# A change to a kernel

A Trainium2 kernel in Tile for eight cores. Each change is traced through the code before it is run; then its result is given, and at the end why.

## The inputs

From the reference program:

~~~python
kernel_name = 'mk_flamingo_gated_d1_seqx_r4_4de3cc'
~~~

The reference program's inputs, by name, type and shape, before any split over the cores:

~~~text
x: bfloat16 [16, 256, 512]
ctx_2048: bfloat16 [16, 256, 512]
g_xattn: bfloat16 [1]
g_ffn: bfloat16 [1]
L0_xattn_Wh: bfloat16 [4, 128, 128]
L0_xattn_wg_w: bfloat16 [512, 512]
L0_xattn_wo_w: bfloat16 [512, 512]
L0_xattn_gn_gamma: bfloat16 [512]
L0_xattn_gn_beta: bfloat16 [512]
L0_ffn_gate_w: bfloat16 [8, 512]
L0_ffn_expert_gate: bfloat16 [8, 352, 512]
L0_ffn_expert_up: bfloat16 [8, 352, 512]
L0_ffn_expert_down: bfloat16 [8, 512, 352]
L0_ffn_shared_gate: bfloat16 [704, 512]
L0_ffn_shared_up: bfloat16 [704, 512]
L0_ffn_shared_down: bfloat16 [512, 704]
~~~

## The kernel

This version passes the check below.

~~~python
import numpy as np
import concourse.bass as bass
from concourse import mybir
from concourse.libnrt import PhysicalAddress, get_dma_mask_from_physical, logical_to_physical_core_id
F32 = mybir.dt.float32
BF = mybir.dt.bfloat16
ACT = mybir.ActivationFunctionType
OP = mybir.AluOpType
X = mybir.AxisListType.X
GROUPS = [list(range(8))]
C = 112
ET = mybir.EngineType
def input_shard_spec():
    return {}
def _decay_table():
    H, S = 4, 256
    gam = 1.0 - 2.0 ** (-5.0 - np.arange(H, dtype=np.float64))
    idx = np.arange(S, dtype=np.float64)
    expo = idx[None, :] - idx[:, None]
    D = np.where(expo[None] <= 0, gam[:, None, None] ** np.minimum(expo, 0)[None], 0.0)
    D = D / np.sqrt(D.sum(axis=-1))[:, None, :] / np.sqrt(128.0)
    t = D.reshape(H, 8, 32, 2, 128).transpose(1, 4, 0, 3, 2)
    return np.ascontiguousarray(t.reshape(8, 128, H * 2 * 32)).astype(np.float32)
def _consts():
    c = np.zeros((128, 128 * 3 + C), np.float32)
    c[:, 0:128] = np.eye(128)
    c[:, 128:256] = np.triu(np.ones((128, 128)), 1)
    c[:, 256:384] = 1.0
    c[:, 384:] = np.arange(C)[None, :]
    return c
def kernel(tc, ins, outs):
    nc = tc.nc
    out = outs[0]
    x8 = ins["x"].rearrange("(r b) s d -> r (b s) d", r=8)
    xq = ins["x"].rearrange("(j b) (r s) d -> r b s j d", b=4, r=8)
    ctx = ins["ctx_2048"].rearrange("b s d -> (b s) d")
    eg = ins["L0_ffn_expert_gate"].rearrange("e i h -> (e i) h")
    eu = ins["L0_ffn_expert_up"].rearrange("e i h -> (e i) h")
    ed = ins["L0_ffn_expert_down"].rearrange("e h i -> (e h) i")
    table = nc.inline_tensor(_decay_table(), name="decay_table")
    consts_d = nc.inline_tensor(_consts(), name="small_consts")
    pid = nc.gpsimd.partition_id()
    with tc.sbuf_pool(name="cst", bufs=1) as cst, tc.sbuf_pool(name="wts", bufs=1) as wts, \
            tc.sbuf_pool(name="pha", bufs=1) as pa, tc.psum_pool(name="ps", bufs=2) as ps:
        cons = cst.tile([128, 384 + C], BF, name="cons")
        ident, tri, ones, iota = cons[:, 0:128], cons[:, 128:256], cons[:, 256:384], cons[:, 384:384 + C]
        g2b = cst.tile([128, 2], BF, name="g2b")
        tg = cst.tile([128, 2], F32, name="tg")
        gnv = cst.tile([8, 128], BF, name="gnv")
        gb = cst.tile([128, 8], F32, name="gb")
        gamf, betf = gb[:, 0:4], gb[:, 4:8]
        ones512 = cst.tile([128, 128], BF, name="ones512")
        nc.vector.memset(ones512[:], 1.0 / 512)
        mhalf = cst.tile([128, 4], F32, name="mhalf")
        gw = cst.tile([8, 512], BF, name="gw")
        gwT = cst.tile([128, 4, 8], BF, name="gwT")
        x1 = cst.tile([128, 4, 512], F32, name="x1")
        hT = cst.tile([128, 4, 512], BF, name="hT")
        wgT_a = wts.tile([128, 4, 8 * 352], BF, name="wge")
        wuT_a = wts.tile([128, 4, 8 * 352], BF, name="wue")
        wdT_a = wts.tile([128, 3, 8 * 512], BF, name="wde")
        wgT_e, wuT_e, wdT_e = ([w[:, :, e * n:(e + 1) * n] for e in range(8)] for w, n in ((wgT_a, 352), (wuT_a, 352), (wdT_a, 512)))
        wgT_s = wts.tile([128, 4, 704], BF, name="wgs")
        wuT_s = wts.tile([128, 4, 704], BF, name="wus")
        wdT_s = wts.tile([128, 6, 512], BF, name="wds")
        def mi(dt=F32, shape=(128, 512)):
            return ps.tile(list(shape), dt, name="mi", tag="mi", bufs=2)
        xs = pa.tile([128, 4, 512], BF, name="xs")
        Wh = pa.tile([128, 4, 128], BF, name="Wh")
        wg = pa.tile([128, 4, 512], BF, name="wg", tag="wg")
        wo = pa.tile([128, 4, 512], BF, name="wo")
        mask = pa.tile([128, 256], F32, name="mask")
        cN = pa.tile([128, 32, 512], BF, name="cN", tag="V")
        pct_cm = tc.sbuf_pool(name="pct", bufs=1)
        pct = pct_cm.__enter__()
        xb = pct.tile([128, 4, 512], BF, name="xb")
        cT = pct.tile([128, 4, 512], BF, name="cT")
        def load_cn(i0, i1):
            for i in range(i0, i1, 4):
                nc.sync.dma_start(out=cN[:, i:i + 4, :], in_=ctx[i * 128:(i + 4) * 128, :].rearrange("(j p) d -> p j d", p=128))
        nc.gpsimd.dma_start(out=cons[:], in_=consts_d[:, :])
        nc.sync.dma_start(out=Wh[:], in_=ins["L0_xattn_Wh"].rearrange("h d e -> d h e"))
        pid_sp = nc.sync.partition_id()
        for j in range(0, 4, 2):
            nc.sync.dma_start(out=xb[:, j:j + 2, :], in_=x8[bass.ds(pid_sp, 1), j * 128:(j + 2) * 128, :].rearrange("o (j p) d -> (o p) j d", p=128))
        nc.gpsimd.dma_start(out=mask[:], in_=table[bass.ds(pid, 1), :, :].rearrange("o p f -> (o p) f"))
        for b in range(4):
            nc.sync.dma_start(out=xs[b * 32:(b + 1) * 32, :, :], in_=xq[bass.ds(pid_sp, 1), b, :, :, :].rearrange("o s j d -> (o s) j d"))
        nc.sync.dma_start_transpose(out=cT[:], in_=ctx[bass.ds(pid_sp * 512, 512), :])
        nc.sync.dma_start(out=wg[:], in_=ins["L0_xattn_wg_w"].rearrange("(k p) j -> p k j", p=128))
        load_cn(0, 16)
        def load_ffn():
            nc.sync.dma_start_transpose(out=wgT_s[:], in_=ins["L0_ffn_shared_gate"][:, :])
            nc.sync.dma_start_transpose(out=wuT_s[:], in_=ins["L0_ffn_shared_up"][:, :])
            nc.sync.dma_start_transpose(out=wdT_s[:, 0:5, :], in_=ins["L0_ffn_shared_down"][:, 0:640])
            nc.sync.dma_start_transpose(out=wdT_s[:, 5:6, :], in_=ins["L0_ffn_shared_down"][:, 576:704])
            for e in range(4):
                nc.sync.dma_start_transpose(out=wgT_a[:, :, e * 704:(e + 1) * 704], in_=eg[e * 704:(e + 1) * 704, :])
                nc.sync.dma_start_transpose(out=wuT_a[:, :, e * 704:(e + 1) * 704], in_=eu[e * 704:(e + 1) * 704, :])
                nc.sync.dma_start_transpose(out=wdT_a[:, 0:2, e * 1024:(e + 1) * 1024], in_=ed[e * 1024:(e + 1) * 1024, 0:256])
                nc.sync.dma_start_transpose(out=wdT_a[:, 2:3, e * 1024:(e + 1) * 1024], in_=ed[e * 1024:(e + 1) * 1024, 224:352])
        sched = tc.manual_schedule(engines={ET.PE, ET.DVE, ET.Activation, ET.Pool})
        sched.__enter__()
        warm = cst.tile([128, 1], F32, name="warm")
        nc.vector.memset(warm[:], 0.0)
        nc.scalar.activation(warm[:], warm[:], ACT.Silu)
        nc.scalar.dma_start(out=gnv[0:4, :], in_=ins["L0_xattn_gn_gamma"].rearrange("(k p) -> k p", p=128))
        nc.scalar.dma_start(out=gnv[4:8, :], in_=ins["L0_xattn_gn_beta"].rearrange("(k p) -> k p", p=128))
        nc.scalar.dma_start(out=gw[:], in_=ins["L0_ffn_gate_w"][:, :])
        nc.scalar.dma_start(out=g2b[:, 0:1], in_=ins["g_xattn"].rearrange("(o n) -> o n", o=1).to_broadcast([128, 1]))
        nc.scalar.dma_start(out=g2b[:, 1:2], in_=ins["g_ffn"].rearrange("(o n) -> o n", o=1).to_broadcast([128, 1]))
        nc.vector.memset(mhalf[:], -0.5)
        nc.vector.memset(ones512[:], 1.0 / 512)
        scx = pct.tile([128, 8, 8, 32], BF, name="scx")
        scr = pct.tile([128, 8, 256], BF, name="scr")
        AT = pa.tile([128, 8, 32], BF, name="AT")
        AT2 = AT[:].rearrange("p a s -> p (a s)")
        def scores(h):
            sc = ps.tile([128, 2, 256], F32, name="sc", tag="vg", bufs=3)
            for tt in range(2):
                for b in range(2):
                    nc.tensor.matmul(sc[:, tt, :], lhsT=cT[:, h, b * 256 + tt * 128:b * 256 + tt * 128 + 128], rhs=qT[:, h, b * 256:b * 256 + 256],
                                     start=(b == 0), stop=(b == 1))
            for tt in range(2):
                (nc.vector.tensor_copy if h % 2 else nc.scalar.copy)(scx[:, :, h * 2 + tt, :], sc[:, tt, :].rearrange("p (r s) -> p r s", r=8))
        xl = pa.tile([128, 4, 512], BF, name="xl", tag="xlw")
        xlT = pa.tile([128, 4, 512], BF, name="xlT", tag="xlT")
        xbl = pct.tile([128, 4, 512], BF, name="xbl")
        xbT = pct.tile([128, 4, 512], BF, name="xbT")
        st = pa.tile([128, 4, 6], F32, name="st", bufs=2)
        def norm_stats(src, n):
            mv = pa.tile([128, 4, 2], F32, name=f"mv{n}")
            rs = pa.tile([128, 4], F32, name=f"rs{n}")
            def stat(j):
                nc.vector.bn_stats(st[:, j, :], src[:, j, :])
                nc.vector.bn_aggr(mv[:, j, :], st[:, j, :])
                if j % 2:
                    js = slice(j - 1, j + 1)
                    nc.vector.tensor_scalar(rs[:, js], mv[:, js, 1], 1e-5, None, OP.add)
                    nc.gpsimd.tensor_tensor(rs[:, js], rs[:, js], mhalf[:, js], OP.pow)
            return mv, rs, stat
        def norm_apply(src, dst, mr):
            for j in range(4):
                nc.vector.tensor_scalar(dst[:, j, :], src[:, j, :], mr[0][:, j, 0:1], mr[1][:, j:j + 1], OP.subtract, OP.mult)
        def norm_transpose(src, dst, eng):
            for h in range(4):
                tp = mi(BF)
                for j in range(4):
                    nc.tensor.transpose(tp[:, j * 128:(j + 1) * 128], src[:, j, h * 128:(h + 1) * 128], ident)
                (nc.vector.tensor_copy if eng[h] else nc.scalar.copy)(dst[:, h, :], tp[:])
        whT = pa.tile([128, 4, 128], BF, name="whT")
        Mh = pa.tile([128, 4, 128], BF, name="Mh")
        qT = pa.tile([128, 4, 512], BF, name="qT", tag="qT")
        warm_src = pct.tile([128, 512], BF, name="warm_src")
        nc.vector.memset(warm_src[:], 0.0)
        def keep_warm(n):
            wp = ps.tile([128, 512], F32, name="wp", tag="y", bufs=1)
            for _ in range(n):
                nc.tensor.matmul(wp[:], lhsT=ones512[:], rhs=warm_src[:], start=True, stop=True)
        wsum = pa.tile([128, 4], F32, name="wsum")
        Wm = pa.tile([128, 4, 128], BF, name="Wm")
        nc.vector.reduce_sum(wsum[:], Wh[:], axis=X)
        for h in range(4):
            nc.vector.tensor_scalar(Wm[:, h, :], ones512[:], wsum[:, h:h + 1], None, OP.mult)
        keep_warm(5)
        tp = mi(BF)
        for h in range(4):
            nc.tensor.transpose(tp[:, h * 128:(h + 1) * 128], Wh[:, h, :], ident)
        nc.scalar.copy(whT[:].rearrange("p h e -> p (h e)"), tp[:])
        mp = mi()
        for h in range(4):
            nc.tensor.matmul(mp[:, h * 128:(h + 1) * 128], lhsT=whT[:, h, :], rhs=whT[:, h, :], start=True, stop=True)
        nc.scalar.copy(Mh[:].rearrange("p h e -> p (h e)"), mp[:])
        keep_warm(2)
        mvb, rsb, stat_b = norm_stats(xb, "b")
        for j in range(4):
            stat_b(j)
        norm_apply(xb, xbl, (mvb, rsb))
        nc.scalar.activation(tg[:], g2b[:], ACT.Tanh)
        tp = mi(BF, (128, 40))
        nc.tensor.transpose(tp[:, 0:8], gnv[:], cons[0:8, 0:8])
        for k in range(4):
            nc.tensor.transpose(tp[:, 8 + k * 8:16 + k * 8], gw[:, k * 128:(k + 1) * 128], cons[0:8, 0:8])
        nc.scalar.copy(gb[:], tp[:, 0:8])
        nc.scalar.copy(gwT[:].rearrange("p k e -> p (k e)"), tp[:, 8:40])
        keep_warm(5)
        ccs_cm = tc.collective(replica_groups=GROUPS, shared_outs=[scr[:]], sems=1)
        ccs = ccs_cm.__enter__()
        msum = pa.tile([128, 3, 4], F32, name="msum")
        mvs = pa.tile([128, 2, 2], F32, name="mvs")
        junk = pct.tile([128, 512], BF, name="junk", bufs=2)
        for j in (2, 3):
            nc.scalar.activation(junk[:], xs[:, j, :], ACT.Identity, accum_out=msum[:, 0, j:j + 1])
        nc.vector.tensor_scalar(msum[:, 0, 2:4], msum[:, 0, 2:4], -1.0 / 512, None, OP.mult)
        for j in (2, 3):
            nc.scalar.activation(junk[:], xs[:, j, :], ACT.Square, bias=msum[:, 0, j:j + 1], accum_out=msum[:, 1, j:j + 1])
        norm_transpose(xbl, xbT, (1, 1, 1, 1))
        keep_warm(1)
        for h in range(4):
            qp = mi()
            nc.tensor.matmul(qp[:], lhsT=Mh[:, h, :], rhs=xbT[:, h, :], start=True, stop=True)
            nc.scalar.copy(qT[:, h, :], qp[:])
            if h < 2:
                keep_warm(1)
        for j in range(2):
            nc.vector.bn_stats(st[:, j, :], xs[:, j, :])
            nc.vector.bn_aggr(mvs[:, j, :], st[:, j, :])
        nc.vector.tensor_scalar(msum[:, 0, 0:2], mvs[:, :, 0], -1.0, None, OP.mult)
        nc.vector.tensor_scalar(msum[:, 2, 0:2], mvs[:, :, 1], 1e-5, None, OP.add)
        nc.vector.tensor_scalar(msum[:, 2, 2:4], msum[:, 1, 2:4], 1.0 / 512, 1e-5, OP.mult, OP.add)
        nc.gpsimd.tensor_tensor(msum[:, 2, :], msum[:, 2, :], mhalf[:], OP.pow)
        def norm_seq(j):
            nc.vector.tensor_scalar(xl[:, j, :], xs[:, j, :], msum[:, 0, j:j + 1], msum[:, 2, j:j + 1], OP.add, OP.mult)
        scores(0)
        norm_seq(0)
        norm_seq(1)
        scores(1)
        norm_seq(2)
        keep_warm(1)
        scores(2)
        scores(3)
        norm_seq(3)
        keep_warm(3)
        inc = ccs.remote_dma_broadcast_einops(scr[:], scx[:].rearrange("p r a s -> p r (a s)"), remote_sem=ccs.sems[0], rearrange="R p S f -> S p R f")
        ccs.wait_inc(ccs.sems[0], inc, acquire=[scr[:]])
        ccs_cm.__exit__(None, None, None)
        nc.vector.memset(cN[:, 16:32, 0:1], 0.0)
        nc.vector.memset(wo[:, :, 0:1], 0.0)
        nc.sync.dma_start(out=wo[:], in_=ins["L0_xattn_wo_w"].rearrange("(k p) j -> p k j", p=128))
        load_cn(16, 32)
        load_ffn()
        norm_transpose(xl, xlT, (0, 1, 0, 1))
        wT = pa.tile([128, 4, 512], BF, name="wT", tag="xlw")
        bW = pa.tile([128, 4, 512], BF, name="bW")
        def gate_w(j):
            wp = mi()
            for k in range(4):
                nc.tensor.matmul(wp[:], lhsT=wg[:, k, j * 128:(j + 1) * 128], rhs=xlT[:, k, :], start=(k == 0), stop=(k == 3))
            wr = pa.tile([128, 512], BF, name="wr", bufs=2)
            nc.scalar.activation(wr[:], wp[:], ACT.Relu)
            return wr
        def gate_scale(j, wr):
            nc.vector.tensor_scalar(wT[:, j, :], wr[:], gamf[:, j:j + 1], None, OP.mult)
            nc.vector.tensor_scalar(bW[:, j, :], wr[:], betg[:, j:j + 1], None, OP.mult)
        betg = cst.tile([128, 4], F32, name="betg")
        nc.vector.tensor_scalar(betg[:], betf, tg[:, 0:1], None, OP.mult)
        for j in range(2):
            gate_scale(j, gate_w(j))
        sc = ps.tile([128, 256], F32, name="scs", tag="y", bufs=1)
        for r in range(8):
            nc.tensor.matmul(sc[:], lhsT=ident, rhs=scr[:, r, :], start=(r == 0), stop=(r == 7))
        am = pct.tile([128, 256], F32, name="am")
        am1 = pct.tile([128, 256], F32, name="am1")
        nc.vector.tensor_tensor(am[:], sc[:], mask[:], OP.mult)
        nc.vector.tensor_scalar(am1[:], am[:], 1.0, None, OP.max)
        nc.vector.scalar_tensor_tensor(AT2, am[:], -1.0, am1[:], OP.mult, OP.max)
        for j in range(2, 4):
            gate_scale(j, gate_w(j))
        def base_mm(j):
            bp = ps.tile([128, 512], F32, name="bp", tag="oa" if j % 2 else "y", bufs=1 + j % 2)
            for k in range(4):
                nc.tensor.matmul(bp[:], lhsT=bW[:, k, j * 128:(j + 1) * 128], rhs=wo[:, k, :], start=(k == 0), stop=False)
            nc.tensor.matmul(bp[:], lhsT=ident, rhs=xs[:, j, :], start=False, stop=True)
            return bp
        oso = [pa.tile([128, 2, 4, 256], BF, name="oso", tag="qT"), pa.tile([128, 2, 4, 256], BF, name="oso1")]
        us = {}
        def attend_u(hf):
            for hp in range(2):
                uT = ps.tile([128, 2, 256], F32, name="uT", tag="oa", bufs=2)
                for hi in range(2):
                    h = hp * 2 + hi
                    for b in range(8):
                        for tt in range(2):
                            nc.tensor.matmul(uT[:, hi, b * 32:(b + 1) * 32], lhsT=cN[:, (hf * 8 + b) * 2 + tt, h * 128:(h + 1) * 128],
                                             rhs=AT[:, h * 2 + tt, :], start=(tt == 0), stop=(tt == 1))
                u = pa.tile([128, 2, 256], BF, name="u", bufs=2)
                (nc.vector.tensor_copy if hp and not hf else nc.scalar.copy)(u[:], uT[:])
                us[hf, hp] = u
        def attend_o(hf):
            Os, Oq = oso[hf][:, 0, :, :], oso[hf][:, 1, :, :]
            oTs = []
            for hp in range(2):
                oT = ps.tile([128, 2, 256], F32, name="oT", tag="vg", bufs=3)
                for hi in range(2):
                    nc.tensor.matmul(oT[:, hi, :], lhsT=Wh[:, hp * 2 + hi, :], rhs=us[hf, hp][:, hi, :], start=True, stop=True)
                oTs.append(oT)
            mu = mi(F32, (128, 256))
            for h in range(4):
                nc.tensor.matmul(mu[:], lhsT=Wm[:, h, :], rhs=us[hf, h // 2][:, h % 2, :], start=(h == 0), stop=(h == 3))
            mus = pa.tile([128, 256], F32, name="mus")
            nc.scalar.copy(mus[:], mu[:])
            for hp in range(2):
                hs = slice(hp * 2, hp * 2 + 2)
                nc.vector.tensor_tensor(Os[:, hs, :], oTs[hp][:], mus[:].rearrange("p (o t) -> p o t", o=1).to_broadcast([128, 2, 256]), OP.subtract)
                nc.scalar.activation(Oq[:, hs, :], Os[:, hs, :], ACT.Square, scale=1.0 / 64.0)
        G2 = pa.tile([128, 2, 4, 256], BF, name="G2", tag="wg")
        def center_g(hf):
            cs = slice(hf * 256, hf * 256 + 256)
            for hp in range(2):
                hs = slice(hp * 2, hp * 2 + 2)
                nc.vector.tensor_tensor(G2[:, hf, hs, :], oso[hf][:, 0, hs, :], wT[:, hs, cs], OP.mult)
        gst = [pa.tile([128, 3, 2], F32, name=f"gst{i}") for i in range(2)]
        rs2 = [pa.tile([128, 2], F32, name=f"rs2{i}") for i in range(2)]
        st2 = [pa.tile([128, 2, 6], F32, name=f"st2{i}") for i in range(2)]
        mv2 = [pa.tile([128, 2, 2], F32, name=f"mv2{i}") for i in range(2)]
        def stats(hf):
            Oq = oso[hf][:, 1, :, :]
            sp = mi(F32, (128, 2))
            for j in range(2):
                for h in range(4):
                    nc.tensor.matmul(sp[:, j:j + 1], lhsT=Oq[:, h, j * 128:(j + 1) * 128], rhs=ones[:, 0:1],
                                     start=(h == 0), stop=(h == 3))
            g = gst[hf]
            nc.vector.tensor_scalar(g[:, 0, :], sp[:], 4096.0 / 512, 1e-3, OP.mult, OP.add)
            nc.gpsimd.tensor_tensor(g[:, 1, :], g[:, 0, :], mhalf[:, 0:2], OP.pow)
        def project(hf, j):
            p1 = mi() if hf else ps.tile([128, 512], F32, name="p1", tag="vg", bufs=3)
            for k in range(4):
                nc.tensor.matmul(p1[:], lhsT=G2[:, hf, k, j * 128:(j + 1) * 128], rhs=wo[:, k, :], start=(k == 0), stop=(k == 3))
            return p1
        def residual(hf, j, p1):
            jj = hf * 2 + j
            if j == 0:
                nc.vector.tensor_scalar(gst[hf][:, 2, :], gst[hf][:, 1, :], tg[:, 0:1], None, OP.mult)
            nc.vector.scalar_tensor_tensor(x1[:, jj, :], p1[:], gst[hf][:, 2, j:j + 1], base[jj], OP.mult, OP.add)
            nc.vector.bn_stats(st2[hf][:, j, :], x1[:, jj, :])
            nc.vector.bn_aggr(mv2[hf][:, j, :], st2[hf][:, j, :])
            nc.vector.tensor_scalar(rs2[hf][:, j:j + 1], mv2[hf][:, j, 1:2], 1e-5, None, OP.add)
            nc.gpsimd.tensor_tensor(rs2[hf][:, j:j + 1], rs2[hf][:, j:j + 1], mhalf[:, 0:1], OP.pow)
        base = [x1[:, j, :] for j in range(4)]
        def base_part(j):
            bp = base_mm(j)
            nc.scalar.copy(x1[:, j, :], bp[:])
        hh = pa.tile([128, 4, 512], BF, name="hh", tag="xlT")
        def norm2(hf, j):
            jj = hf * 2 + j
            nc.vector.tensor_scalar(hh[:, jj, :], x1[:, jj, :], mv2[hf][:, j, 0:1], rs2[hf][:, j:j + 1], OP.subtract, OP.mult)
        def transpose_hh(hf, j):
            jj = hf * 2 + j
            tp = mi(BF)
            for h in range(4):
                nc.tensor.transpose(tp[:, h * 128:(h + 1) * 128], hh[:, jj, h * 128:(h + 1) * 128], ident)
            (nc.scalar.copy if j else nc.vector.tensor_copy)(hT[:, :, jj * 128:(jj + 1) * 128], tp[:].rearrange("p (h t) -> p h t", h=4))
        attend_u(0)
        attend_o(0)
        base_part(0)
        base_part(1)
        center_g(0)
        stats(0)
        p1 = [project(0, 0), project(0, 1)]
        attend_u(1)
        residual(0, 0, p1[0])
        residual(0, 1, p1[1])
        norm2(0, 0)
        base_part(2)
        transpose_hh(0, 0)
        norm2(0, 1)
        base_part(3)
        transpose_hh(0, 1)
        pct_cm.__exit__(None, None, None)
        with tc.sbuf_pool(name="pm", bufs=1) as pm:
            cwb = pm.tile([128, 4, 8], BF, name="cwb")
            Ph = [pa.tile([128, 2, 8, C], BF, name="Ph", tag="bW"), None]
            Pw = [pa.tile([128, 2, 8, C], BF, name="Pw0", tag="qT"), None]
            fullest = pm.tile([1, 3], F32, name="fullest")
            fullest_i = pm.tile([1, 1], mybir.dt.int32, name="fullest_i")
            S = {}
            rt = {}
            bc = lambda a: a.to_broadcast([128, 2, 8])
            def logits_mm(hf):
                j0 = hf * 2
                lp = mi(F32, (128, 2, 8))
                for j in range(2):
                    for k in range(4):
                        nc.tensor.matmul(lp[:, j, :], lhsT=hT[:, k, (j0 + j) * 128:(j0 + j + 1) * 128], rhs=gwT[:, k, :], start=(k == 0), stop=(k == 3))
                r = pm.tile([128, 6, 2, 8], F32, name="r", bufs=2)
                lg, tt_, ee, sel, posm, m8 = (r[:, i, :, :] for i in range(6))
                selb = pm.tile([128, 2, 8], BF, name="selb", bufs=2)
                rt[hf] = (lg, tt_, ee, sel, posm, m8, selb)
                nc.vector.tensor_copy(lg, lp[:])
                for j in range(2):
                    nc.vector.max(m8[:, j, :], lg[:, j, :])
                nc.vector.tensor_tensor(sel, lg, bc(m8[:, :, 1:2]), OP.is_ge)
                nc.vector.tensor_copy(selb[:], sel)
                nc.vector.tensor_tensor(lg, lg, bc(m8[:, :, 0:1]), OP.subtract)
                nc.scalar.activation(tt_, lg, ACT.Tanh, scale=0.5)
                nc.vector.tensor_scalar(posm, sel, -1024.0, 1024.0, OP.mult, OP.add)
            def slots(hf):
                lg, tt_, ee, sel, posm, m8, selb = rt[hf]
                pp = mi(F32, (128, 3, 8))
                nc.tensor.matmul(pp[:, 0, :], lhsT=tri, rhs=selb[:, 0, :], start=True, stop=True)
                nc.tensor.matmul(pp[:, 1, :], lhsT=ones, rhs=selb[:, 0, :], start=True, stop=False)
                nc.tensor.matmul(pp[:, 1, :], lhsT=tri, rhs=selb[:, 1, :], start=False, stop=True)
                for j in range(2):
                    nc.tensor.matmul(pp[:, 2, :], lhsT=ones, rhs=selb[:, j, :], start=(j == 0), stop=(j == 1))
                nc.vector.tensor_tensor(posm, posm, pp[:, 0:2, :], OP.add)
                nc.vector.tensor_reduce(fullest[0:1, hf:hf + 1], pp[0:1, 2, :], axis=X, op=OP.max)
                if hf:
                    nc.vector.tensor_tensor(fullest[0:1, 2:3], fullest[0:1, 0:1], fullest[0:1, 1:2], OP.max)
                    nc.vector.tensor_copy(fullest_i[0:1, :], fullest[0:1, 2:3])
            def one_hot(hf, i):
                posm = rt[hf][4]
                j, e0 = i % 2, i // 2 * 4
                nc.vector.tensor_tensor(Ph[hf][:, j, e0:e0 + 4, :], posm[:, j, e0:e0 + 4].rearrange("p (e o) -> p e o", o=1).to_broadcast([128, 4, C]),
                                        iota.rearrange("p (o c) -> p o c", o=1).to_broadcast([128, 4, C]), OP.is_equal)
            def weights(hf):
                lg, tt_, ee, sel, posm, m8, selb = rt[hf]
                ss = pm.tile([128, 2, 2], F32, name="ss", bufs=2)
                nc.vector.tensor_scalar(ee, tt_, -1.0, 1.0, OP.mult, OP.add)
                nc.vector.tensor_scalar(tt_, tt_, 1.0, None, OP.add)
                nc.vector.reciprocal(ee, ee)
                nc.vector.tensor_tensor(ee, ee, tt_, OP.mult)
                nc.vector.reduce_sum(ss[:, :, 0], ee, axis=X)
                nc.vector.tensor_tensor(ee, ee, sel, OP.mult)
                nc.vector.reduce_sum(ss[:, :, 1], ee, axis=X)
                nc.vector.scalar_tensor_tensor(ss[:, :, 1], ss[:, :, 0], 1e-20, ss[:, :, 1], OP.mult, OP.add)
                nc.vector.reciprocal(ss[:, :, 1], ss[:, :, 1])
                nc.vector.tensor_tensor(cwb[:, hf * 2:hf * 2 + 2, :], ee, bc(ss[:, :, 1:2]), OP.mult)
            def weigh(hf, q):
                for j in range(2):
                    nc.gpsimd.tensor_tensor(Pw[hf][:, j, q * 4:q * 4 + 4, :], Ph[hf][:, j, q * 4:q * 4 + 4, :],
                                            cwb[:, hf * 2 + j, q * 4:q * 4 + 4].rearrange("p (e o) -> p e o", o=1).to_broadcast([128, 4, C]), OP.mult)
            def scatter_mat(hf, q):
                s4 = pm.tile([128, 4, 256], BF, name="S", bufs=4)
                tp = mi(BF, (128, 4, 256))
                for e in range(4):
                    for j in range(2):
                        nc.tensor.transpose(tp[0:C, e, j * 128:(j + 1) * 128], Pw[hf][:, j, q * 4 + e, :], ident)
                nc.scalar.copy(s4[0:C, :, :], tp[0:C, :, :])
                S[hf, q] = s4
            ob = [pm.tile([128, 2, 512], BF, name=f"ob{i}") for i in range(2)]
            ev = pa.tile([128, 8, 2048], BF, name="ev", tag="V")
            acc = {}
            I0S = [0, 128, 256, 384, 512, 576]
            def shared_m(a, m, hf, c0, n):
                gu = ps.tile([128, 512], F32, name="gu", tag="vg", bufs=3)
                s = pm.tile([128, 256], BF, name="s", bufs=2)
                if m == 4:
                    for k in range(4):
                        nc.tensor.matmul(gu[:, 0:n], lhsT=wcomb[:, k, :], rhs=hT[:, k, hf * 256 + c0:hf * 256 + c0 + n], start=(k == 0), stop=(k == 3))
                    nc.scalar.activation(s[64:128, 0:n], gu[0:64, 0:n], ACT.Silu)
                    nc.vector.tensor_tensor(a[0:64, m, c0:c0 + n], s[64:128, 0:n], gu[64:128, 0:n], OP.mult)
                    return
                for half, w in ((0, wgT_s), (1, wuT_s)):
                    for k in range(4):
                        nc.tensor.matmul(gu[:, half * 256 + c0:half * 256 + c0 + n], lhsT=w[:, k, I0S[m]:I0S[m] + 128],
                                         rhs=hT[:, k, hf * 256 + c0:hf * 256 + c0 + n], start=(k == 0), stop=(k == 3))
                nc.scalar.activation(s[:, 0:n], gu[:, c0:c0 + n], ACT.Silu)
                nc.vector.tensor_tensor(a[:, m, c0:c0 + n], s[:, 0:n], gu[:, 256 + c0:256 + c0 + n], OP.mult)
            def shared_down(a, j, dst, start, stop, d0=0, d1=512):
                for m in range(6):
                    nc.tensor.matmul(dst[:, 0:d1 - d0], lhsT=a[:, m, j * 128:(j + 1) * 128], rhs=wdT_s[:, m, d0:d1], start=start and m == 0, stop=stop and m == 5)
            def new_acc(hf):
                acc[hf] = [ps.tile([128, 512], F32, name="acc", tag="oa", bufs=2) for _ in range(2)]
            def leftovers():
                cwo = pm.tile([128, 4, 8], F32, name="cwo")
                for hf in range(2):
                    sel, posm = rt[hf][3], rt[hf][4]
                    o = cwo[:, hf * 2:hf * 2 + 2, :]
                    nc.vector.scalar_tensor_tensor(o, posm, float(C), sel, OP.is_ge, OP.mult)
                    nc.vector.tensor_tensor(o, o, cwb[:, hf * 2:hf * 2 + 2, :], OP.mult)
                    nc.vector.tensor_scalar(o, o, tg[:, 1:2], None, OP.mult)
                with tc.For_i(0, 8) as e:
                    a = pm.tile([128, 3, 512], BF, name="a", bufs=2)
                    s = pa.tile([128, 4, 512], BF, name="s_all", tag="qT")
                    for m, i0 in enumerate([0, 128, 224]):
                        gp, up = (ps.tile([128, 512], F32, name="gu", tag="vg", bufs=3) for _ in range(2))
                        for p_, w in ((gp, wgT_a), (up, wuT_a)):
                            for k in range(4):
                                nc.tensor.matmul(p_[:], lhsT=w[:, k, bass.ds(e * 352 + i0, 128)], rhs=hT[:, k, :], start=(k == 0), stop=(k == 3))
                        nc.scalar.activation(s[:, m, :], gp[:], ACT.Silu)
                        nc.vector.tensor_tensor(a[:, m, :], s[:, m, :], up[:], OP.mult)
                    for jj in range(4):
                        yp = mi()
                        for m in range(3):
                            n = 96 if m == 1 else 128
                            nc.tensor.matmul(yp[:], lhsT=a[0:n, m, jj * 128:(jj + 1) * 128], rhs=wdT_a[0:n, m, bass.ds(e * 512, 512)],
                                             start=(m == 0), stop=(m == 2))
                        nc.vector.scalar_tensor_tensor(x1[:, jj, :], yp[:], cwo[:, jj, bass.ds(e, 1)], x1[:, jj, :], OP.mult, OP.add)
            xes, gus, aes, yes = {}, {}, {}, {}
            def r_gather(hf, e):
                xp = mi(F32, (128, 4 * C))
                for c in range(4):
                    for j in range(2):
                        nc.tensor.matmul(xp[:, c * C:(c + 1) * C], lhsT=hh[:, hf * 2 + j, c * 128:(c + 1) * 128],
                                         rhs=Ph[hf][:, j, e, :], start=(j == 0), stop=(j == 1))
                xe = pm.tile([128, 4, C], BF, name="xe", bufs=2)
                nc.vector.tensor_copy(xe[:].rearrange("p c n -> p (c n)"), xp[:])
                xes[hf, e] = xe
            def r_gateup(hf, e):
                xe = xes.pop((hf, e))
                gp, up = (ps.tile([128, 3 * C], F32, name="gu", tag="vg", bufs=3) for _ in range(2))
                s = pm.tile([128, 3 * C], BF, name="se", bufs=2)
                ae = pm.tile([128, 3 * C], BF, name="ae", bufs=2)
                for p_, w in ((gp, wgT_e[e]), (up, wuT_e[e])):
                    for m, i0 in enumerate([0, 128, 224]):
                        for k in range(4):
                            nc.tensor.matmul(p_[:, m * C:(m + 1) * C], lhsT=w[:, k, i0:i0 + 128], rhs=xe[:, k, :], start=(k == 0), stop=(k == 3))
                    if p_ is gp:
                        nc.scalar.activation(s[:], gp[:], ACT.Silu)
                nc.vector.tensor_tensor(ae[:], s[:], up[:], OP.mult)
                aes[hf, e] = ae
            def r_down(hf, e):
                ae = aes.pop((hf, e))
                yp = ps.tile([128, 512], F32, name="yp", tag="y", bufs=1)
                for m in range(3):
                    n = 96 if m == 1 else 128
                    nc.tensor.matmul(yp[0:C, :], lhsT=ae[0:n, m * C:(m + 1) * C], rhs=wdT_e[e][0:n, m, :], start=(m == 0), stop=(m == 2))
                ye = pm.tile([128, 512], BF, name="ye", bufs=2)
                nc.scalar.copy(ye[0:C, :], yp[0:C, :])
                yes[hf, e] = ye
            def r_scatter(hf, e, start, stop):
                ye = yes.pop((hf, e))
                for j in range(2):
                    nc.tensor.matmul(acc[hf][j][:], lhsT=S[hf, e // 4][0:C, e % 4, j * 128:(j + 1) * 128], rhs=ye[0:C, :],
                                     start=start, stop=stop or (hf == 1 and j == 1 and e == 7))
            def finish_tile(hf, j, d0=0, d1=512):
                nc.vector.scalar_tensor_tensor(ob[hf][:, j, d0:d1], acc[hf][j][:, d0:d1], tg[:, 1:2], x1[:, hf * 2 + j, d0:d1], OP.mult, OP.add)
            pieces_out = [(ob[0][:].rearrange("p j d -> p (j d)"), 0, 1024), (ob[1][:, 0, 0:256], 1024, 1280), (ob[1][:, 0, 256:512], 1280, 1536),
                          (ob[1][:, 1, 0:256], 1536, 1792), (ob[1][:, 1, 256:512], 1792, 2048)]
            def send_all(cc):
                for arm in tc.SwitchCoreId([ET.Pool]):
                    first = arm.logical - arm.logical % 8
                    phys = [logical_to_physical_core_id(first + r, arm.node_id_4, trn_type="TRN2") for r in range(8)]
                    rank = arm.logical % 8
                    to = PhysicalAddress.from_phys(phys[0])
                    counts = [bin(get_dma_mask_from_physical(p, phys[0])).count("1") for p in phys]
                    for k, (src, c0, c1) in enumerate(pieces_out):
                        cc.remote_dma(ev[:, rank, c0:c1], src, remote_sem=cc.sems[k], pid=to.pnc, routing_id=arm.pa.rid,
                                      dma_engine_mask=get_dma_mask_from_physical(phys[rank], phys[0]))
                    if rank == 0:
                        for k, (src, c0, c1) in enumerate(pieces_out):
                            cc.wait_inc(cc.sems[k], sum(counts), acquire=[ev[:, :, c0:c1]])
            def store(jj, d0=0, d1=512):
                for b4 in range(4):
                    nc.sync.dma_start(out=out[jj * 4 + b4, :, d0:d1].rearrange("(r s) d -> s r d", r=8),
                                      in_=ev[b4 * 32:(b4 + 1) * 32, :, jj * 512 + d0:jj * 512 + d1])
            wcomb = pm.tile([128, 4, 128], BF, name="wcomb")
            nc.scalar.copy(wcomb[:, :, 0:64], wgT_s[:, :, 512:576])
            nc.scalar.copy(wcomb[:, :, 64:128], wuT_s[:, :, 512:576])
            logits_mm(0)
            a0 = pm.tile([128, 6, 256], BF, name="a", bufs=2)
            nc.gpsimd.memset(a0[64:128, 4, :], 0.0)
            attend_o(1)
            shared_m(a0, 0, 0, 0, 256)
            slots(0)
            for m in range(1, 5):
                shared_m(a0, m, 0, 0, 256)
                one_hot(0, m - 1)
            shared_m(a0, 5, 0, 0, 256)
            center_g(1)
            weights(0)
            weigh(0, 0)
            weigh(0, 1)
            r_gather(0, 0)
            new_acc(0)
            shared_down(a0, 0, acc[0][0], True, False)
            r_gather(0, 1)
            shared_down(a0, 1, acc[0][1], True, False)
            stats(1)
            r_gateup(0, 0)
            scatter_mat(0, 0)
            Ph[1] = pm.tile([128, 2, 8, C], BF, name="P1", tag="P")
            seq = [(hf, e) for hf in range(2) for e in range(8)]
            n = len(seq)
            for i in range(n + 1):
                if i == 3:
                    transpose_hh(1, 1)
                if i + 2 < n:
                    r_gather(*seq[i + 2])
                if i + 1 < n:
                    r_gateup(*seq[i + 1])
                if i < n:
                    r_down(*seq[i])
                if i == n - 1:
                    a1 = pm.tile([128, 6, 256], BF, name="a", bufs=2)
                    nc.gpsimd.memset(a1[64:128, 4, :], 0.0)
                    shared_m(a1, 0, 1, 0, 128)
                if i >= 1:
                    hf, e = seq[i - 1]
                    if (hf, e) == (1, 0):
                        new_acc(1)
                    if i == n:
                        shared_m(a1, 1, 1, 0, 128)
                        shared_m(a1, 2, 1, 0, 128)
                    r_scatter(hf, e, start=(hf == 1 and e == 0), stop=(hf == 0 and e == 7))
                    if (hf, e) == (0, 7):
                        for j in range(2):
                            finish_tile(0, j)
                if i == 0:
                    scatter_mat(0, 1)
                    residual(1, 0, project(1, 0))
                elif i == 1:
                    residual(1, 1, project(1, 1))
                    norm2(1, 0)
                elif i == 2:
                    norm2(1, 1)
                    transpose_hh(1, 0)
                elif i == 3:
                    logits_mm(1)
                elif i == 4:
                    cc_cm = tc.collective(replica_groups=GROUPS, shared_outs=[ev[:]], sems=5)
                    cc = cc_cm.__enter__()
                    slots(1)
                    for q in range(2):
                        one_hot(1, q)
                elif i == 5:
                    for q in range(2, 4):
                        one_hot(1, q)
                    weights(1)
                    Pw[1] = pa.tile([128, 2, 8, C], BF, name="Pw1", tag="xlw")
                    weigh(1, 0)
                    weigh(1, 1)
                elif i == 6:
                    most = nc.values_load(fullest_i[0:1, 0:1], min_val=0, max_val=256)
                    with tc.If(most > C):
                        leftovers()
                elif i == 7:
                    scatter_mat(1, 0)
                elif i == 8:
                    scatter_mat(1, 1)
            nc.vector.scalar_tensor_tensor(x1[:, 3, :], acc[1][1][:], tg[:, 1:2], x1[:, 3, :], OP.mult, OP.add)
            for m in range(3, 6):
                shared_m(a1, m, 1, 0, 128)
            shared_m(a1, 0, 1, 128, 128)
            shared_m(a1, 1, 1, 128, 128)
            shared_down(a1, 0, acc[1][0], False, True)
            finish_tile(1, 0, 0, 256)
            finish_tile(1, 0, 256, 512)
            for m in range(2, 6):
                shared_m(a1, m, 1, 128, 128)
            for d0 in (0, 256):
                dp = mi(F32, (128, 256))
                shared_down(a1, 1, dp, True, True, d0, d0 + 256)
                nc.vector.scalar_tensor_tensor(ob[1][:, 1, d0:d0 + 256], dp[:], tg[:, 1:2], x1[:, 3, d0:d0 + 256], OP.mult, OP.add)
            send_all(cc)
            with tc.If(pid_sp == 0):
                store(0)
                store(1)
                for jj in (2, 3):
                    store(jj, 0, 256)
                    store(jj, 256, 512)
            cc_cm.__exit__(None, None, None)
            sched.__exit__(None, None, None)
~~~

## The check

Each version is built for the chip and then run in the instruction-level simulator with its race detector on. The run must end, and the outputs must be finite and agree with the reference within bounds. A version can fail by a data race, a semaphore race, a deadlock, NaN or inf, wrong values, a read of memory that it has not written, or a refusal by the build. The simulator fills memory that was never written with NaN and refuses most reads of bytes that still belong to an earlier tile. Tile gives a tile its slot at its first write; tiles of one tag take their slots in the order in which the code first writes them, while other ready work may be reordered; a deadlock over slots is found when the kernel is built.

## Change 1, to the kernel above

~~~diff
--- before.py
+++ after.py
@@ -8,7 +8,7 @@
 OP = mybir.AluOpType
 X = mybir.AxisListType.X
 GROUPS = [list(range(8))]
-C = 112
+C = 104
 ET = mybir.EngineType
 def input_shard_spec():
     return {}
@@ -257,7 +257,7 @@
         for j in range(2, 4):
             gate_scale(j, gate_w(j))
         def base_mm(j):
-            bp = ps.tile([128, 512], F32, name="bp", tag="oa" if j % 2 else "y", bufs=1 + j % 2)
+            bp = ps.tile([128, 512], F32, name="bp", tag="oa" if j == 1 else "y", bufs=2 if j == 1 else 1)
             for k in range(4):
                 nc.tensor.matmul(bp[:], lhsT=bW[:, k, j * 128:(j + 1) * 128], rhs=wo[:, k, :], start=(k == 0), stop=False)
             nc.tensor.matmul(bp[:], lhsT=ident, rhs=xs[:, j, :], start=False, stop=True)
@@ -277,7 +277,6 @@
                 (nc.vector.tensor_copy if hp and not hf else nc.scalar.copy)(u[:], uT[:])
                 us[hf, hp] = u
         def attend_o(hf):
-            Os, Oq = oso[hf][:, 0, :, :], oso[hf][:, 1, :, :]
             oTs = []
             for hp in range(2):
                 oT = ps.tile([128, 2, 256], F32, name="oT", tag="vg", bufs=3)
@@ -289,6 +288,10 @@
                 nc.tensor.matmul(mu[:], lhsT=Wm[:, h, :], rhs=us[hf, h // 2][:, h % 2, :], start=(h == 0), stop=(h == 3))
             mus = pa.tile([128, 256], F32, name="mus")
             nc.scalar.copy(mus[:], mu[:])
+            return oTs, mus
+        def center(hf, om):
+            oTs, mus = om
+            Os, Oq = oso[hf][:, 0, :, :], oso[hf][:, 1, :, :]
             for hp in range(2):
                 hs = slice(hp * 2, hp * 2 + 2)
                 nc.vector.tensor_tensor(Os[:, hs, :], oTs[hp][:], mus[:].rearrange("p (o t) -> p o t", o=1).to_broadcast([128, 2, 256]), OP.subtract)
@@ -340,9 +343,9 @@
             tp = mi(BF)
             for h in range(4):
                 nc.tensor.transpose(tp[:, h * 128:(h + 1) * 128], hh[:, jj, h * 128:(h + 1) * 128], ident)
-            (nc.scalar.copy if j else nc.vector.tensor_copy)(hT[:, :, jj * 128:(jj + 1) * 128], tp[:].rearrange("p (h t) -> p h t", h=4))
+            nc.vector.tensor_copy(hT[:, :, jj * 128:(jj + 1) * 128], tp[:].rearrange("p (h t) -> p h t", h=4))
         attend_u(0)
-        attend_o(0)
+        center(0, attend_o(0))
         base_part(0)
         base_part(1)
         center_g(0)
@@ -355,7 +358,7 @@
         base_part(2)
         transpose_hh(0, 0)
         norm2(0, 1)
-        base_part(3)
+        om1 = attend_o(1)
         transpose_hh(0, 1)
         pct_cm.__exit__(None, None, None)
         with tc.sbuf_pool(name="pm", bufs=1) as pm:
@@ -535,15 +538,15 @@
                 for b4 in range(4):
                     nc.sync.dma_start(out=out[jj * 4 + b4, :, d0:d1].rearrange("(r s) d -> s r d", r=8),
                                       in_=ev[b4 * 32:(b4 + 1) * 32, :, jj * 512 + d0:jj * 512 + d1])
+            logits_mm(0)
+            a0 = pm.tile([128, 6, 256], BF, name="a", bufs=2)
+            nc.gpsimd.memset(a0[64:128, 4, :], 0.0)
+            center(1, om1)
+            shared_m(a0, 0, 0, 0, 256)
+            slots(0)
             wcomb = pm.tile([128, 4, 128], BF, name="wcomb")
             nc.scalar.copy(wcomb[:, :, 0:64], wgT_s[:, :, 512:576])
             nc.scalar.copy(wcomb[:, :, 64:128], wuT_s[:, :, 512:576])
-            logits_mm(0)
-            a0 = pm.tile([128, 6, 256], BF, name="a", bufs=2)
-            nc.gpsimd.memset(a0[64:128, 4, :], 0.0)
-            attend_o(1)
-            shared_m(a0, 0, 0, 0, 256)
-            slots(0)
             for m in range(1, 5):
                 shared_m(a0, m, 0, 0, 256)
                 one_hot(0, m - 1)
@@ -557,6 +560,7 @@
             shared_down(a0, 0, acc[0][0], True, False)
             r_gather(0, 1)
             shared_down(a0, 1, acc[0][1], True, False)
+            base_part(3)
             stats(1)
             r_gateup(0, 0)
             scatter_mat(0, 0)
@@ -564,12 +568,12 @@
             seq = [(hf, e) for hf in range(2) for e in range(8)]
             n = len(seq)
             for i in range(n + 1):
-                if i == 3:
-                    transpose_hh(1, 1)
                 if i + 2 < n:
                     r_gather(*seq[i + 2])
                 if i + 1 < n:
                     r_gateup(*seq[i + 1])
+                if i == 3:
+                    transpose_hh(1, 1)
                 if i < n:
                     r_down(*seq[i])
                 if i == n - 1:
~~~

### Trace

1. The hunks, in order.
 - `C = 104`: widths of `iota`, `Ph`, `Pw`, `xe`, `gp`/`up`, the row range `0:C`, and the overflow threshold.
 - `base_mm`: j=3 moves from PSUM tag "oa" (2 slots) to "y" (1 slot); j=0, 2 stay on "y", j=1 on "oa".
 - `attend_o` is split. It returns two "vg" tiles and `mus`; `center` does the subtract and Square into `oso[hf]`.
 - `transpose_hh`: the copy into `hT` is always on Vector.
 - `center(0, attend_o(0))`: same order as before.
 - `base_part(3)` leaves its place before `transpose_hh(0, 1)`; `om1 = attend_o(1)` takes it.
 - `logits_mm(0)`, `a0` and `center(1, om1)` now come before the `wcomb` copies.
 - `base_part(3)` is put after `shared_down(a0, 1, ...)`, before `stats(1)`.
 - `transpose_hh(1, 1)` at i=3 moves behind `r_gather` and `r_gateup`.

2. C = 104. `_consts` is 384+104 = 488 columns wide and `cons` is `[128, 384 + C]`, so they agree. `xp` has 416 fp32 = 1664 B and `gu` 312 fp32 = 1248 B, each inside a 2048 B bank. The transposes in `scatter_mat` write 128 columns per (e, j), which is even, into rows 0:104; `tp` is 4·256·2 = 2048 B. `S`, `ye` and `yp` all use `0:C`. Do tokens with slots 104 to 111 get lost? `leftovers` tests `posm >= float(C)` and the branch tests `most > C`, both with the new C. No stale 112 remains in the file.

3. The "vg" tag, 3 slots. From `attend_o(0)` on, the order of first writes is oT, oT (half 0), p1, p1, then oT, oT (half 1), then the `gu` tiles. The half-1 oT tiles need half-0 oT and p1 slots. Half-0 oT tiles are read by `center(0, ...)`, and the p1 tiles by `residual(0, 0)` and `residual(0, 1)`, all written before `om1 = attend_o(1)`. The first `gu` in `shared_m(a0, 0, ...)` can take the third slot, and the next ones follow `center(1, om1)`, which is ahead of them on Vector. No cycle there.

4. The "mi" tag, 2 slots. `mu` of half 1 is freed by `nc.scalar.copy(mus[:], mu[:])` inside `attend_o`. The following `tp` and `lp` are freed by Vector copies. `mus` has one slot; its half-0 readers are the subtracts in `center(0, ...)`, written earlier. `us[1, *]` are written in `attend_u(1)` before `attend_o(1)`. This place is in order.

5. `hT` on Vector: `tp` is a bf16 PSUM tile, the output is SBUF and there is one input, which is legal. `wcomb` is first read in `shared_m` at m=4, and the loop `for m in range(1, 5)` is after the two Scalar copies.

6. The moved `base_part(3)`. It calls `base_mm(3)`, whose reads are `lhsT=bW[:, k, j * 128:(j + 1) * 128]`, `rhs=wo[:, k, :]`, `xs[:, j, :]` and `ident`, and it writes `x1[:, 3, :]`. The first reader of `x1[:, 3, :]` as base is `residual(1, 1, ...)` at i=1, later, so that value comes in time. On "y", the previous tile is bp of j=2, freed by its Scalar copy; the next is `yp` in `r_down(0, 0)`, later. PSUM is in order. `wo` and `xs` are each untagged by others, so they still hold their data.

7. Is `bW` still alive at that point? `bW = pa.tile([128, 4, 512], BF, name="bW")` takes its own name as tag, in pool `pa` with `bufs=1`. Another tile names that tag: `Ph = [pa.tile([128, 2, 8, C], BF, name="Ph", tag="bW"), None]`. So `bW` and `Ph[0]` share one slot. `Ph[0]` gets it at its first write, `one_hot(0, 0)`, in the loop `for m in range(1, 5)` at m=1. A tile gives up its slot only after all its accessors.

8. Accessors of `bW`: `gate_scale` writes (Vector), then `base_mm` for j=0, 1, 2, and now j=3. In the printed order:
 - Vector: `one_hot(0, 0)`, which waits for the release of `bW`.
 - PE: `r_gather(0, 0)` reading `rhs=Ph[hf][:, j, e, :]`, which waits for `one_hot(0, 0)`.
 - PE: `shared_down(a0, 0, ...)`, `r_gather(0, 1)`, `shared_down(a0, 1, ...)`.
 - PE: `base_mm(3)`, four matmuls reading `bW`, the last accessors.
 The release needs the `base_mm(3)` matmuls. They stand behind `r_gather(0, 0)` on PE, which needs `one_hot(0, 0)`, which needs the release.

9. Could the scheduler lift `base_mm(3)` over `r_gather(0, 0)`? The region is under `tc.manual_schedule(engines={ET.PE, ET.DVE, ET.Activation, ET.Pool})`, whose name and engine list say that PE and Vector keep the written order. MATMULs on TensorE also start and complete in program order. Vector has a second lock: `shared_m(a0, 2, ...)`'s multiply, which frees `gu` slots and feeds `shared_down(a0, 0, ...)`, stands behind `one_hot(0, 0)`. Nothing breaks the circle. In the version before, `base_part(3)` stood ahead of `pct_cm.__exit__` and of every `one_hot`, so the release came first.

10. Could it instead be overwritten data? That would need `Ph[0]` to receive the slot with `bW` readers outstanding; the release depends on every accessor, later ones included, so waiting is what results rather than a stale read.

11. Remaining places. `Pw[0]` shares "qT" with `oso[0]`, whose last readers `center_g(0)` and `stats(0)` are earlier. `oso[1]` has its own tag; `center(1, om1)` writes it before `center_g(1)`. `hh[:, 3]` for `transpose_hh(1, 1)` is written by `norm2(1, 1)` at i=2, and `logits_mm(1)` reads `hT` after it within i=3. The "mi" tile there follows `r_gather(0, 5)`'s `xp`, freed by a Vector copy. These stay sound.

12. Weighing. The one fault is the slot cycle on tag "bW": `one_hot(0, 0)` → `base_mm(3)` → `r_gather(0, 0)` → `one_hot(0, 0)`. It rests on fixed engine order, so it is certain on every schedule and is met while the kernel is being scheduled. Expected: a deadlock over slots, reported by the build.

Verdict before the run: it deadlocks (chance of passing: 4 in 100).

### Result

The version deadlocked.

~~~text
concourse.bass_interp.DeadlockException: Deadlock detected!
Tile Ph_702 (needed by I-769, InstTensorTensor from kernel.py::407) is waiting for a slot of tag 'bW' of pool 'pha' (bufs=1); all of that tag's slots are held by bW_393.
Tile gu_805 (needed by I-807, InstMatmult from kernel.py::449) is waiting for a slot of tag 'vg' of pool 'ps' (bufs=3); all of that tag's slots are held by gu_770, gu_783, gu_796.
Tile s_797 (needed by I-802, InstActivation from kernel.py::444) is waiting for a slot of tag 's' (without tag= or offset=, a tile's tag is its name) of pool 'pm' (bufs=2); all of that tag's slots are held by s_771, s_784.
If the tiles on a line above must be live at the same time, raise bufs= for their tag or give some of them another tag.
Core 0, ins I-781, InstTensorTensor from kernel.py::452 deadlocked waiting for instruction I-769, InstTensorTensor from kernel.py::407 to start in instruction I-781
Core 0, ins I-782, InstTensorTensor from kernel.py::407 deadlocked waiting for instruction I-781, InstTensorTensor from kernel.py::452 to start in instruction I-782
Core 0, ins I-794, InstTensorTensor from kernel.py::452 deadlocked waiting for instruction I-782, InstTensorTensor from kernel.py::407 to start in instruction I-794
Core 0, ins I-795, InstTensorTensor from kernel.py::407 deadlocked waiting for instruction I-794, InstTensorTensor from kernel.py::452 to start in instruction I-795
Core 0, ins I-803, InstTensorTensor from kernel.py::445 deadlocked waiting for instruction I-802, InstActivation from kernel.py::444 to complete in instruction I-803
Core 0, ins I-803, InstTensorTensor from kernel.py::445 deadlocked waiting for instruction I-795, InstTensorTensor from kernel.py::407 to start in instruction I-803
Core 0, ins I-804, InstTensorTensor from kernel.py::407 deadlocked waiting for instruction I-803, InstTensorTensor from kernel.py::445 to start in instruction I-804
[cut]
~~~

## Why change 1 failed

Another version passed the same check. Against the failing version:

~~~diff
--- before.py
+++ after.py
@@ -542,6 +542,7 @@
             a0 = pm.tile([128, 6, 256], BF, name="a", bufs=2)
             nc.gpsimd.memset(a0[64:128, 4, :], 0.0)
             center(1, om1)
+            base_part(3)
             shared_m(a0, 0, 0, 0, 256)
             slots(0)
             wcomb = pm.tile([128, 4, 128], BF, name="wcomb")
@@ -560,7 +561,6 @@
             shared_down(a0, 0, acc[0][0], True, False)
             r_gather(0, 1)
             shared_down(a0, 1, acc[0][1], True, False)
-            base_part(3)
             stats(1)
             r_gateup(0, 0)
             scatter_mat(0, 0)
~~~

`bW` and `Ph[0]` share the single slot of tag "bW" in pool `pha`: `bW` by its name, `Ph[0]` by `tag="bW"`. The failing version puts `base_part(3)`, whose matmuls read `lhsT=bW[:, k, j * 128:(j + 1) * 128]`, after the loop that first writes `Ph[0]`. That first write, `one_hot(0, 0)`, is I-769 and waits for `bW_393` to be released.

The release needs `base_mm(3)`, which stands later on TensorE. Counting down the loop, the Vector instructions behind I-769 are likely the `shared_m` multiplies for m=2 (I-781), m=3 (I-794) and m=4 (I-803), with the `one_hot` calls between them. None can start. So `gu_770`, `gu_783` and `gu_796` fill the three "vg" slots, and the matmul I-807 for m=5 cannot get `gu_805`. TensorE stops there and never reaches `base_mm(3)`. Even past that point, `r_gather(0, 0)` reads `Ph[0]` and also stands ahead of it.

The repair adds `base_part(3)` directly after `center(1, om1)` and removes the later call. The last `bW` reader then precedes every `one_hot`, so the circle is cured and no check is silenced. The deciding rule, that a slot is freed only after all its tile's accessors, is Tile's. The message confirms who holds the slot.

On a chip. The build stops while the instructions are being ordered, so no program exists and nothing reaches a chip.

The trace in hindsight. The forecast was right. Steps 7 and 8 decided it: the shared tag "bW", then the last `bW` reader placed behind the first write of `Ph[0]`. Step 9 read the fixed order from the name and arguments of `manual_schedule`. The message supports this for Vector, where each instruction waits for its predecessor to start.

Step 8 closed the circle through `r_gather(0, 0)`, a real dependency. The stop that the message shows on TensorE is earlier, at I-807 waiting for a "vg" slot, which is the second lock named in step 9. The passing version keeps the width 104, the split of `attend_o`, the `hT` copies on Vector and the moved `transpose_hh(1, 1)`. That bears out steps 2 to 5 and 11 for the simulator, except that the output does not show whether the overflow branch, `leftovers`, ran.

To carry over. When a call that reads a tile is moved later under a fixed engine order, find every other tile with the same tag. Check that the moved read still comes before the first write of the next tile in that slot, in particular when the tag has one buffer.
